# A change to a kernel

A Trainium2 kernel in raw Bass. Each change is traced through the code before it is run; then its result is given, and at the end why.

## The inputs

The reference program's inputs, by name, type and shape:

~~~text
L0_attn_x: float32 [16, 512, 128]
L0_attn_context: float32 [2, 256, 128]
L0_attn_Wqkvu: float32 [512, 128]
L0_attn_bqkvu: float32 [512]
L0_attn_Wout: float32 [128, 128]
L0_attn_bout: float32 [128]
L0_attn_theta: float32 [16, 1, 8]
L0_attn_ln_w: float32 [128]
L0_attn_ln_b: float32 [128]
L0_ffn_gate_weight: float32 [16, 128]
L0_ffn_We_gate: float32 [16, 128, 64]
L0_ffn_We_up: float32 [16, 128, 64]
L0_ffn_We_down: float32 [16, 64, 128]
L0_ffn_Ws_gate: float32 [128, 128]
L0_ffn_Ws_up: float32 [128, 128]
L0_ffn_Ws_down: float32 [128, 128]
L1_attn_ln_scale: float32 [128]
L1_attn_ln_bias: float32 [128]
L1_attn_wq: float32 [128, 128]
L1_attn_wk: float32 [128, 128]
L1_attn_wv: float32 [128, 128]
L1_ffn_w1: float32 [128, 512]
L1_ffn_b1: float32 [512]
L1_ffn_w2: float32 [512, 128]
L1_ffn_b2: float32 [128]
~~~

## The kernel

This version passes the check below. Parts that the changes do not touch are left out, as marked.

~~~python
from contextlib import ExitStack
import numpy as np
import concourse.bass as bass
from concourse import mybir
F32 = mybir.dt.float32
F32R = mybir.dt.float32r
ALU = mybir.AluOpType
ACT = mybir.ActivationFunctionType
AX = mybir.AxisListType
P = 128
NB = 16
N = 512
T = N // P
D = 128
H, DH = 16, 8
E = 16
I_E = 64
TE = E * I_E // P
NT = TE + 1
FT = 4
GRP = 4
HG = H // GRP
EPS = 1e-5
EPS_IN = 1e-6
SM_SCALE = float(D) ** -0.5
BIG_ROUND = 12582912.0
TWO_PI = (6.28125, 0.0019350051879882812, 3.020991e-07)
PI_32 = 3.1415925
class Signal:
    def __init__(self, sem, per, pre=0):
        self.sem, self.per, self.pre = sem, per, pre
    def at(self, i, n):
        return i * self.per + (self.pre + n)
class Chain:
    def __init__(self, eng, sem, per):
        self.eng, self.sem, self.per = eng, sem, per
        self.base, self.n = 0, 0
    def enter(self, turn):
        self.outside = self.base + self.n
        self.base, self.n = turn * self.per + self.outside, 0
    def leave(self, turns):
        assert self.n == self.per, f"chain: {self.n} steps in a turn, {self.per} declared"
        self.base, self.n = self.outside + turns * self.per, 0
    def step(self, ins):
        ins.then_inc(self.sem, 1)
        self.n += 1
    def settle(self):
        self.eng.wait_ge(self.sem, self.base + self.n)
MAX_ROW = 3 * DH
MOE, ATT, MLP = "moe", "att", "mlp"
SLOTS = [(MOE, 0), (MOE, 1), (ATT, 0), (ATT, 1), (MOE, 0), (MOE, 1), (MLP, 0), (MLP, 1)]
NS = len(SLOTS)
TILES = {MOE: NT, ATT: 0, MLP: FT}
def before(q, weight):
    return sum(weight[SLOTS[s % NS][0]] for s in range(q))
G_W = {MOE: NT, ATT: 0, MLP: FT}
U_W = {MOE: NT, ATT: 0, MLP: 0}
C_W = {MOE: TE, ATT: 0, MLP: 0}
D_W = {MOE: NT, ATT: 1, MLP: FT}
M_W = {MOE: 1, ATT: 0, MLP: 0}
A_W = {MOE: 0, ATT: 1, MLP: 0}
N_MOE, N_ATT = before(NS, M_W), before(NS, A_W)
DVE_STEPS = NS + 21 * N_MOE + 4 * N_ATT
POOL_STEPS = NS + 3 * N_ATT
def build_front(nc, weights, x_dram, mid_dram, ident_dram, turns):
    w = weights
    with ExitStack() as ctx:
        def sb(name, shape, dt=F32):
            return ctx.enter_context(nc.sbuf_tensor(name, shape, dt))
        def ps(name, shape):
            return ctx.enter_context(nc.psum_tensor(name, shape, F32))
        def sig(name, per, pre=0):
            return Signal(ctx.enter_context(nc.semaphore(name)), per, pre)
# ... lines 74 to 116 left out
        G = [ps(f"G{k}", [P, T, P]) for k in range(2)]
        U = [ps(f"U{k}", [P, T, P]) for k in range(2)]
        C = ps("C", [P, T, P])
        Y = ps("Y", [P, T, P])
        Z = ps("Z", [P, T, P])
        L = ps("L", [P, T, P])
        KVU = [G[1], U[0], U[1], C]
# ... lines 124 to 163 left out
        dve_own = ctx.enter_context(nc.semaphore("dve_own"))
        pool_own = ctx.enter_context(nc.semaphore("pool_own"))
# ... lines 166 to 173 left out
            def store(i):
                for p in range(2):
                    sp.wait_ge(res_done.sem, res_done.at(i, NS - 2 + p + 1))
                    sp.dma_start(md[i * 2 + p], xw[p][:]).then_inc(stored[p].sem, 16)
# ... lines 178 to 192 left out
            def rsqrt(out, tmp, mean_var, i, ready, n, done):
                pool.wait_ge(ready.sem, ready.at(i, n + 1))
                own.step(nc.gpsimd.tensor_tensor(tmp[:], mean_var[:, :, 1], w["eps"][:], ALU.add))
                own.settle()
                nc.gpsimd.tensor_tensor(out[:], tmp[:], w["minus_half"][:], ALU.pow).then_inc(done.sem, 1)
            def prep(q, i):
                rsqrt(rstd, vpe, mv, i, mv_ready, q, rstd_ready)
# ... lines 200 to 224 left out
            def split_high(q, i):
                act.wait_ge(zT_ready.sem, zT_ready.at(i, q + 1))
                nc.scalar.activation(xh[q % 2][:], Z[:], ACT.Copy).then_inc(xh_ready.sem, 1)
            def logits_half(q, i):
                if SLOTS[q % NS][0] == MOE:
                    u = before(q, M_W)
                    act.wait_ge(logits_ready.sem, logits_ready.at(i, u + 1))
                    nc.scalar.activation(lb[:], L[:, :, E:2 * E], ACT.Copy).then_inc(lb_ready.sem, 1)
            def scores(q, i):
                if SLOTS[q % NS][0] == MOE:
                    u = before(q, M_W)
                    act.wait_ge(lg_ready.sem, lg_ready.at(i, u + 1))
                    nc.scalar.activation(en[:], lg[:], ACT.Exp, scale=-1.0).then_inc(score_ready.sem, 1)
# ... lines 238 to 284 left out
            def step(ins):
                own.step(ins)
            def source(q):
                return xin[q % NS] if q % NS < 2 else xw[q % 2]
            def wait_source(q, i):
                if q % NS < 2:
                    p = q % NS
                    dve.wait_ge(x_loaded[p].sem, x_loaded[p].at(i, 16 * (1 + q // NS)))
                else:
                    dve.wait_ge(res_done.sem, res_done.at(i, q - 1))
            def mean_var(src, st, m):
                for t in range(T):
                    ins = nc.vector.bn_stats(st[:, t], src[:, t])
                step(ins)
            def aggregate(st, m, done):
                own.settle()
                nc.vector.memset(nudge[:], 0.0)
                for t in range(T):
                    ins = nc.vector.bn_aggr(m[:, t], st[:, t])
                ins.then_inc(done.sem, 1)
            def prep_stats(q, i):
                wait_source(q, i)
                mean_var(source(q), stats, mv)
            def prep_aggregate(q, i):
                aggregate(stats, mv, mv_ready)
            def prep_normalise(q, i):
                dve.wait_ge(rstd_ready.sem, rstd_ready.at(i, q + 1))
                for t in range(T):
                    ins = nc.vector.tensor_scalar(z[:, t], source(q)[:, t], mv[:, t, 0:1], rstd[:, t:t + 1],
                                                  ALU.subtract, ALU.mult)
                ins.then_inc(z_ready.sem, 1)
            def prep_split_low(q, i):
                dve.wait_ge(xh_ready.sem, xh_ready.at(i, q + 1))
                nc.vector.tensor_tensor(xl[q % 2][:], Z[:], xh[q % 2][:], ALU.subtract).then_inc(xl_ready.sem, 1)
            def prep_logits(q, i):
                if SLOTS[q % NS][0] == MOE:
                    u = before(q, M_W)
                    dve.wait_ge(lb_ready.sem, lb_ready.at(i, u + 1))
                    nc.vector.tensor_tensor(lg[:], L[:, :, 0:E], lb[:], ALU.add).then_inc(lg_ready.sem, 1)
            def wide(t):
                return t[:].broadcast_to([P, T, E])
            def pick(values, best, mask, pos):
                step(nc.vector.tensor_reduce(best[:], values[:], AX.X, ALU.max))
                own.settle()
                step(nc.vector.tensor_tensor(hit[:], values[:], wide(best), ALU.is_equal))
                own.settle()
                step(nc.vector.tensor_tensor(hit[:], hit[:], w["ramp"][:], ALU.mult))
                own.settle()
                step(nc.vector.tensor_reduce(pos[:], hit[:], AX.X, ALU.max))
                own.settle()
                step(nc.vector.tensor_tensor(mask[:], hit[:], wide(pos), ALU.is_equal))
            def prep_top1(q, i):
                if SLOTS[q % NS][0] == MOE:
                    u = before(q, M_W)
                    dve.wait_ge(score_ready.sem, score_ready.at(i, u + 1))
                    step(nc.vector.tensor_scalar(en[:], en[:], 1.0, None, ALU.add))
                    own.settle()
                    step(nc.vector.reciprocal(sc[:], en[:]))
                    own.settle()
                    pick(sc, m1, first, r1)
            def prep_top2(q, i):
                if SLOTS[q % NS][0] == MOE:
                    own.settle()
                    step(nc.vector.scalar_tensor_tensor(out=rest[:], in0=first[:], scalar=-2.0, in1=sc[:],
                                                        op0=ALU.mult, op1=ALU.add))
                    own.settle()
                    pick(rest, m1, second, r1)
# ... lines 352 to 469 left out
        def _(pe):
            def flat(t):
                return t[:].rearrange("p a b -> p (a b)")
            def transposes(q, i):
                pe.wait_ge(z_ready.sem, z_ready.at(i, q + 1))
                for t in range(T):
                    mm = pe.transpose(Z[:, t], z[:, t], w["ident"][:])
                mm.then_inc(zT_ready.sem, 1)
            def logits(q, i):
                if SLOTS[q % NS][0] == MOE:
                    pe.wait_ge(xl_ready.sem, xl_ready.at(i, q + 1))
                    for t in range(T):
                        pe.matmul(L[:, t, 0:2 * E], xh[q % 2][:, t], w["router"][:], start=True, stop=False,
                                  skip_group_check=True)
                        mm = pe.matmul(L[:, t, 0:2 * E], xl[q % 2][:, t], w["router"][:], start=False, stop=True,
                                       skip_group_check=True)
                    mm.then_inc(logits_ready.sem, 1)
            def product(bank, wh, wl, q):
                a, b = flat(xh[q % 2]), flat(xl[q % 2])
                pe.matmul(flat(bank), wh, a, start=True, stop=False)
                pe.matmul(flat(bank), wl, a, start=False, stop=False)
                return pe.matmul(flat(bank), wh, b, start=False, stop=True)
            def down(hid, wd, first, i, q):
                if first:
                    pe.wait_ge(res_done.sem, res_done.at(i, q))
                for t in range(T):
                    mm = pe.matmul(Y[:, t], hid[:, t], wd, start=(first and t == 0), stop=True,
                                   skip_group_check=True)
                mm.then_inc(down_done.sem, 1)
            transposes(0, 0)
            logits(0, 0)
            with pe.Fori(0, turns) as i:
                for q, (kind, p) in enumerate(SLOTS):
                    g0, u0, c0 = (before(q, x) for x in (G_W, U_W, C_W))
                    pe.wait_ge(xl_ready.sem, xl_ready.at(i, q + 1))
                    if kind == MOE:
                        u = before(q, M_W)
                        def dowN_MOE(n):
                            if n == 0:
                                pe.wait_ge(up_used.sem, up_used.at(i, u0 + 1))
                            else:
                                pe.wait_ge(h_ready.sem, h_ready.at(i, c0 + n))
                            down(h[n % 3], w["wd"][:, n], n == 0, i, q)
                        for n in range(NT):
# ... lines 514 to 524 left out
                            if n >= 1:
# ... lines 526 to 528 left out
                                pe.matmul(flat(C), w["pairs"][:, n - 1], flat(cT[u % 2]), start=True,
                                          stop=True).then_inc(weight_ready.sem, 1)
                            if n == 4:
                                transposes(q + 1, i)
# ... lines 533 to 535 left out
                    elif kind == ATT:
                        a = before(q, A_W)
                        product(G[0], w["wqh"][:], w["wql"][:], q).then_inc(q_mm.sem, 1)
                        for t in range(T):
                            o = flat(KVU[t])[:, 0:3 * D]
                            pe.matmul(o, xh[q % 2][:, t], w["wkvuh"][:], start=True, stop=False)
                            pe.matmul(o, xh[q % 2][:, t], w["wkvul"][:], start=False, stop=False)
                            pe.matmul(o, xl[q % 2][:, t], w["wkvuh"][:], start=False, stop=True).then_inc(kvu_mm.sem, 1)
                        pe.wait_ge(qa_ready.sem, qa_ready.at(i, a + 1))
                        pe.wait_ge(kc_ready.sem, kc_ready.at(i, a + 1))
                        for c in range(2):
                            for t in range(T):
                                mm = pe.matmul(G[0][:, c], kc[:, c, t], kvu[:, t, D:2 * D], start=(t == 0),
                                               stop=(t == T - 1), skip_group_check=True)
                        mm.then_inc(kv_mm.sem, 1)
                        transposes(q + 1, i)
                        pe.wait_ge(qc_ready.sem, qc_ready.at(i, a + 1))
                        pe.wait_ge(kvm_ready.sem, kvm_ready.at(i, a + 1))
                        for t in range(T):
                            for c in range(2):
                                mm = pe.matmul(G[1][:, t], qc[:, c, t], kvm[:, c], start=(c == 0), stop=(c == 1),
                                               skip_group_check=True)
                        mm.then_inc(o_mm.sem, 1)
                        logits(q + 1, i)
                        pe.wait_ge(og_ready.sem, og_ready.at(i, a + 1))
                        for t in range(T):
                            mm = pe.transpose(U[0][:, t], og[:, t], w["ident"][:])
                        mm.then_inc(oT_mm.sem, 1)
                        pe.wait_ge(oT_ready.sem, oT_ready.at(i, a + 1))
                        down(oT, w["wout"][:], True, i, q)
                    else:
                        for n in range(FT):
# ... lines 568 to 573 left out
                            if n == 2:
                                transposes(q + 1, i)
                        pe.wait_ge(act_done.sem, act_done.at(i, g0 + FT))
                        down(h[(FT - 1) % 3], w["w2"][:, FT - 1], False, i, q)
                        logits(q + 1, i)
SCHEDULE = [
    [("qk", 0, 6)], [("ot", -1, 3), ("qk", 0, 7)], [], [("nm", 0, 1)],
    [("ft", -1, 0)], [("ot", 0, 0), ("g", -1, 0)], [("g", -1, 1), ("g", -1, 2)], [("nm", 0, 2), ("xt", 1, 0)],
    [("g", -1, 3), ("qk", 1, 0)], [("ot", 0, 1), ("qk", 1, 1)], [("y", -1, 0)], [("nm", 0, 3), ("qk", 1, 2)],
    [("qk", 1, 3), ("v", 1, 0)], [("ot", 0, 2), ("qk", 1, 4)], [("qk", 1, 5)], [("nm", 1, 0)]]
SMALL = sum(SCHEDULE, [])
STEPS = GRP * T
AHEAD = 5
UNITS = STEPS * HG
BACK_DVE = 2 * (3 + GRP)
BACK_POOL = 2 * 4
def build_back(nc, weights, mid_dram, out_dram, batches):
    w = weights
    with ExitStack() as ctx:
        def sb(name, shape, dt=F32):
            return ctx.enter_context(nc.sbuf_tensor("b_" + name, shape, dt))
        def ps(name, shape=(P, T, P)):
            return ctx.enter_context(nc.psum_tensor("b_" + name, list(shape), F32))
        def sig(name, per):
            return Signal(ctx.enter_context(nc.semaphore("b_" + name)), per)
# ... lines 599 to 601 left out
        xx = [sb(f"xx{p}", [P, T, D]) for p in range(2)]
# ... lines 603 to 605 left out
        qt = [sb(f"qt{g}", [P, T, P], F32R) for g in range(GRP)]
        kt_ = [sb(f"kt{g}", [P, T, P], F32R) for g in range(GRP)]
        kz = [sb(f"kz{g}", [P, HG, T, P], F32R) for g in range(GRP)]
        qm = [sb(f"qm{k}", [P, T, P], F32R) for k in range(2)]
        nm = [sb(f"nm{k}", [P, T, P]) for k in range(2)]
        va = [sb(f"va{p}", [P, T, H, 32]) for p in range(2)]
        pr = [sb(f"pr{k}", [P, HG, N]) for k in range(2)]
        oTs = [sb(f"oTs{k}", [P, T, P]) for k in range(2)]
        rden = sb("rden", [P, T, HG, 1])
        osum = sb("osum", [P, T, D])
        xf = sb("xf", [P, T, D])
# ... lines 617 to 620 left out
        hid = [sb(f"hid{n}", [P, T, P]) for n in range(FT)]
        res = [sb(f"res{p}", [P, T, D]) for p in range(2)]
        nudge = sb("nudge", [P, 1])
        norm = {k: (sb(f"st{k}", [P, T, 6]), sb(f"mv{k}", [P, T, 2]), sb(f"ve{k}", [P, T]), sb(f"rs{k}", [P, T]))
                for k in ("1", "2", "f")}
        ST = [ps(f"ST{k}") for k in range(3)]
        MX = [ps(f"MX{k}") for k in range(2)]
        PV = ps("PV")
        M = [ps(f"M{k}") for k in range(2)]
        loaded = [sig(f"loaded{p}", 16) for p in range(2)]
# ... lines 631 to 635 left out
        zf_ready = sig("zf_ready", 1)
        xn_ready = sig("xn_ready", 1)
        xx_ready = sig("xx_ready", 1)
        xfb_ready = sig("xfb_ready", 1)
        xf_ready = sig("xf_ready", 1)
# ... lines 641 to 644 left out
        cleared = ctx.enter_context(nc.semaphore("b_cleared"))
        scores_mm = sig("scores_mm", UNITS)
        exp_done = sig("exp_done", UNITS)
# ... lines 648 to 650 left out
        max_done = sig("max_done", UNITS)
        per = {"qk": 2 * GRP, "ot": GRP, "nm": GRP, "ft": 1, "g": FT, "y": 1, "xt": 1, "v": 1}
        made = {k: sig(f"made_{k}", n) for k, n in per.items()}
        used = {k: sig(f"used_{k}", n) for k, n in per.items()}
        dve_own = ctx.enter_context(nc.semaphore("b_dve_own"))
        pool_own = ctx.enter_context(nc.semaphore("b_pool_own"))
        md = mid_dram.rearrange("b (p t) d -> b p t d", p=P)
        od = out_dram.rearrange("b (p t) d -> b p t d", p=P)
        class Batch:
            def __init__(self, turn, off):
                self.turn, self.off = turn, off
                self.parity = off % 2
                known = isinstance(turn, int)
                self.exists = not known or 0 <= 2 * turn + off < batches
            def __add__(self, k):
                return Batch(self.turn, self.off + k)
            @property
            def number(self):
                return self.turn * 2 + self.off
            def at(self, signal, n):
                return self.turn * (2 * signal.per) + (self.off * signal.per + n)
            def at_own(self, signal, n):
                return self.turn * signal.per + ((self.off - self.parity) // 2 * signal.per + n)
        def bank_of(name, n):
            return M[[(a, c) for a, _, c in SMALL].index((name, n)) % 2]
        def program(eng, batch_steps, chain=None):
            for off in (-1, 0, 1):
                batch_steps(Batch(0, off))
            last = batches // 2 - 1
            if last > 1:
                with eng.Fori(1, last) as i:
                    if chain:
                        chain.enter(i - 1)
                    batch_steps(Batch(i, 0))
                    batch_steps(Batch(i, 1))
                    if chain:
                        chain.leave(last - 1)
            for off in (0, 1, 2):
                batch_steps(Batch(last, off))
        block = ctx.enter_context(nc.Block())
        @block.sync
        def _(sp):
            def spread_keys(B, g):
                if not B.exists:
                    return
                sp.wait_ge(used["qk"].sem, B.at(used["qk"], 2 * g + 1))
                if isinstance(B.turn, int) and B.number == 0:
                    sp.wait_ge(cleared, g + 1)
                else:
                    sp.wait_ge(scores_mm.sem, (B + -1).at(scores_mm, (g + 1) * T * HG))
                for j in range(HG):
                    rows = slice(32 * j, 32 * j + 32)
                    sp.dma_start(kz[g][rows, j].bitcast(F32), kt_[g][rows].bitcast(F32)).then_inc(spread[g].sem, 16)
            def batch_steps(B):
                nxt, prv = B + 1, B + -1
                if nxt.exists:
                    p = nxt.parity
                    if not isinstance(nxt.turn, int) or nxt.number >= 2:
                        sp.wait_ge(xx_ready.sem, B.at(xx_ready, 0))
                    sp.dma_start(x[p][:], md[nxt.number]).then_inc(loaded[p].sem, 16)
                spread_keys(B, GRP - 1)
                spread_keys(nxt, 0)
                if prv.exists:
                    p = prv.parity
                    sp.wait_ge(used["y"].sem, prv.at(used["y"], 1))
                    sp.dma_start(od[prv.number], res[p][:]).then_inc(stored[p].sem, 16)
                for g in range(1, GRP - 1):
                    spread_keys(nxt, g)
            program(sp, batch_steps)
            for p in range(2):
                sp.wait_ge(stored[p].sem, 16 * (batches // 2))
        @block.gpsimd
        def _(pool):
            own = Chain(pool, pool_own, BACK_POOL)
            def rsqrt(k, B, eps):
                _, mv, ve, rs = norm[k]
                pool.wait_ge(mv_ready[k].sem, B.at(mv_ready[k], 1))
                own.step(nc.gpsimd.tensor_tensor(ve[:], mv[:, :, 1], w[eps][:], ALU.add))
                own.settle()
                nc.gpsimd.tensor_tensor(rs[:], ve[:], w["minus_half"][:], ALU.pow).then_inc(rs_ready[k].sem, 1)
            def batch_steps(B):
                nxt, prv = B + 1, B + -1
                if nxt.exists:
                    rsqrt("1", nxt, "eps")
                    rsqrt("2", nxt, "eps_in")
                if prv.exists:
                    rsqrt("f", prv, "eps")
                if nxt.exists:
                    pool.wait_ge(z2_ready.sem, nxt.at(z2_ready, 1))
                    own.step(nc.gpsimd.tensor_tensor(xn[:], z[:], w["lns"][:], ALU.mult))
                    own.settle()
                    nc.gpsimd.tensor_tensor(xn[:], xn[:], w["lnsb"][:], ALU.add).then_inc(xn_ready.sem, 1)
                    pool.wait_ge(xn_ready.sem, nxt.at(xn_ready, 1))
                    nc.gpsimd.tensor_tensor(xx[nxt.parity][:], x[nxt.parity][:], xn[:],
                                            ALU.add).then_inc(xx_ready.sem, 1)
                if prv.exists:
                    nc.gpsimd.tensor_tensor(xfb[:], xf[:], w["b2h"][:], ALU.add).then_inc(xfb_ready.sem, 1)
            for g in range(GRP):
                nc.gpsimd.memset(kz[g][:].bitcast(F32), 0.0).then_inc(cleared, 1)
            for p in range(2):
                own.step(nc.gpsimd.memset(va[p][:], 0.0))
# ... lines 752 to 756 left out
        def _(act):
            def small(B, name, n):
                if not B.exists:
                    return
                p = B.parity
                act.wait_ge(made[name].sem, B.at(made[name], n + 1))
                m = bank_of(name, n)
                if name == "qk":
                    if not isinstance(B.turn, int) or B.number * 2 * GRP + n >= 2:
                        act.wait_ge(used["qk"].sem, B.at(used["qk"], n - 1))
                    if n % 2 == 1:
                        ins = nc.scalar.activation(part[0][:], m[:], ACT.Copy, scale=w["keep"][:, 0:1])
                    else:
                        ins = nc.scalar.activation(part[1][:], m[:], ACT.Identity, scale=w["keep"][:, 2:3],
                                                   bias=w["keep"][:, 4:5])
                    ins.then_inc(part_ready.sem, 1)
                elif name == "xt":
                    nc.scalar.activation(xh[p][:], m[:], ACT.Copy).then_inc(xh_ready.sem, 1)
                elif name == "ft":
                    nc.scalar.activation(fh[:], m[:], ACT.Copy).then_inc(fh_ready.sem, 1)
                elif name == "v":
                    nc.scalar.activation(va[p][:, :, :, 0:DH], m[:].rearrange("p t (h e) -> p t h e", h=H),
                                         ACT.Copy).then_inc(used["v"].sem, 1)
                elif name == "g":
                    nc.scalar.activation(hid[n][:], m[:], ACT.Relu, bias=w["b1"][:, n:n + 1]).then_inc(used["g"].sem, 1)
            def weights_out(B, g):
                if B.exists:
                    act.wait_ge(pv_mm.sem, B.at(pv_mm, T * (g + 1)))
                    nc.scalar.activation(oTs[g % 2][:], PV[:], ACT.Copy).then_inc(pv_out.sem, 1)
            def batch_steps(B):
                nxt, prv = B + 1, B + -1
                for k in range(STEPS):
                    for j in range(HG):
                        if B.exists:
                            u = k * HG + j
                            act.wait_ge(scores_mm.sem, B.at(scores_mm, u + 1))
                            if j == 0 and (k >= 2 or not isinstance(B.turn, int) or B.number > 0):
                                act.wait_ge(pv_mm.sem, B.at(pv_mm, k - 1))
                            nc.scalar.activation(pr[k % 2][:, j], ST[u % 3][:].rearrange("p a b -> p (a b)"),
                                                 ACT.Exp, scale=SM_SCALE).then_inc(exp_done.sem, 1)
                        if j == 1 and k % T == 0:
                            if k == 0:
                                weights_out(prv, GRP - 1)
                            else:
                                weights_out(B, k // T - 1)
                        if j == 1:
                            for name, rel, n in SCHEDULE[k]:
                                if name not in ("ot", "nm", "y"):
                                    small(B + rel, name, n)
            program(act, batch_steps)
        @block.vector
        def _(dve):
            own = Chain(dve, dve_own, BACK_DVE)
            def stats(k, src):
                st, mv, _, _ = norm[k]
                for t in range(T):
                    ins = nc.vector.bn_stats(st[:, t], src[:, t])
                own.step(ins)
                own.settle()
                nc.vector.memset(nudge[:], 0.0)
                for t in range(T):
                    ins = nc.vector.bn_aggr(mv[:, t], st[:, t])
                ins.then_inc(mv_ready[k].sem, 1)
            def normalise(k, out, src, B, done):
                _, mv, _, rs = norm[k]
                dve.wait_ge(rs_ready[k].sem, B.at(rs_ready[k], 1))
                for t in range(T):
                    ins = nc.vector.tensor_scalar(out[:, t], src[:, t], mv[:, t, 0:1], rs[:, t:t + 1],
                                                  ALU.subtract, ALU.mult)
                ins.then_inc(done.sem, 1)
            def small(B, name, n):
                if not B.exists:
                    return
                p = B.parity
                m = bank_of(name, n)
                if name == "qk":
                    dve.wait_ge(part_ready.sem, B.at(part_ready, n + 1))
                    out, c = (kt_ if n % 2 == 0 else qt)[n // 2], 3 if n % 2 == 0 else 1
                    if n % 2 == 0 and (not isinstance(B.turn, int) or B.number > 0):
                        dve.wait_ge(spread[n // 2].sem, B.at(spread[n // 2], 0))
                    nc.vector.scalar_tensor_tensor(out=out[:], in0=m[:], scalar=w["keep"][:, c:c + 1],
                                                   in1=part[1 - n % 2][:], op0=ALU.mult,
                                                   op1=ALU.add).then_inc(used["qk"].sem, 1)
                elif name == "xt":
                    dve.wait_ge(xh_ready.sem, B.at(xh_ready, 1))
                    nc.vector.tensor_tensor(xl[p][:], m[:], xh[p][:], ALU.subtract).then_inc(used["xt"].sem, 1)
                elif name == "ft":
                    dve.wait_ge(fh_ready.sem, B.at(fh_ready, 1))
                    nc.vector.tensor_tensor(fl[:], m[:], fh[:], ALU.subtract).then_inc(used["ft"].sem, 1)
                elif name == "nm":
                    dve.wait_ge(made["nm"].sem, B.at(made["nm"], n + 1))
                    nc.vector.tensor_tensor(qm[n % 2][:], qt[n][:], m[:], ALU.subtract).then_inc(used["nm"].sem, 1)
                elif name == "ot":
                    dve.wait_ge(made["ot"].sem, B.at(made["ot"], n + 1))
                    if n > 0 or not isinstance(B.turn, int) or B.number > 0:
                        dve.wait_ge(used["ot"].sem, B.at(used["ot"], n))
                    o = m[:].rearrange("p t (j r) -> p t j r", j=HG)
                    own.step(nc.vector.reciprocal(rden[:], o[:, :, :, DH:DH + 1]))
                    own.settle()
                    for t in range(T):
                        ins = nc.vector.tensor_tensor(
                            osum[:, t, n * HG * DH:(n + 1) * HG * DH].rearrange("p (j e) -> p j e", j=HG),
                            o[:, t, :, 0:DH], rden[:, t].broadcast_to([P, HG, DH]), ALU.mult)
                    ins.then_inc(used["ot"].sem, 1)
                elif name == "y":
                    dve.wait_ge(made["y"].sem, B.at(made["y"], 1))
                    dve.wait_ge(xfb_ready.sem, B.at(xfb_ready, 1))
                    if not isinstance(B.turn, int) or B.number >= 2:
                        dve.wait_ge(stored[p].sem, B.at_own(stored[p], 0))
                    nc.vector.scalar_tensor_tensor(out=res[p][:], in0=m[:], scalar=0.5, in1=xfb[:], op0=ALU.mult,
                                                   op1=ALU.add).then_inc(used["y"].sem, 1)
            def side(B, k):
                nxt, prv = B + 1, B + -1
                if k == 0 and nxt.exists:
                    p = nxt.parity
                    dve.wait_ge(loaded[p].sem, nxt.at_own(loaded[p], 16))
                    stats("1", x[p])
                if k == 1 and nxt.exists:
                    normalise("1", z, x[nxt.parity], nxt, z1_ready)
                if k == 2 and nxt.exists:
                    dve.wait_ge(z1_ready.sem, nxt.at(z1_ready, 1))
                    stats("2", z)
                if k == 2 and prv.exists:
                    dve.wait_ge(used["ot"].sem, prv.at(used["ot"], GRP))
                    dve.wait_ge(xx_ready.sem, prv.at(xx_ready, 1))
                    if not isinstance(prv.turn, int) or prv.number >= 1:
                        dve.wait_ge(xfb_ready.sem, prv.at(xfb_ready, 0))
                    nc.vector.tensor_tensor(xf[:], osum[:], xx[prv.parity][:], ALU.add).then_inc(xf_ready.sem, 1)
                    dve.wait_ge(xf_ready.sem, prv.at(xf_ready, 1))
                    stats("f", xf)
                if k == 3 and nxt.exists:
                    normalise("2", z, z, nxt, z2_ready)
                if k == 3 and prv.exists:
                    normalise("f", zf, xf, prv, zf_ready)
            def maximum(B, u):
                g, j, t = u // (HG * T), u // T % HG, u % T
                dve.wait_ge(first_mm.sem, B.at(first_mm, u + 1))
                c = 32 * j + MAX_ROW
                nc.vector.tensor_reduce(nm[g % 2][:, t, c:c + 1], MX[u % 2][:].rearrange("p a b -> p (a b)"), AX.X,
                                        ALU.max).then_inc(max_done.sem, 1)
            def batch_steps(B):
                for k in range(STEPS):
                    C, s = (B, k + AHEAD) if k + AHEAD < STEPS else (B + 1, k + AHEAD - STEPS)
                    if C.exists:
                        for t in range(T):
                            maximum(C, s * T + t)
                    for name, rel, n in SCHEDULE[k]:
                        if name not in ("v", "g"):
                            small(B + rel, name, n)
                    side(B, k)
# ... lines 907 to 911 left out
        def _(pe):
            def flat(t):
                return t[:].rearrange("p a b -> p (a b)")
            def product(bank, wh, wl, a, b):
                pe.matmul(flat(bank), wh, flat(a), start=True, stop=False)
                pe.matmul(flat(bank), wl, flat(a), start=False, stop=False)
                return pe.matmul(flat(bank), wh, flat(b), start=False, stop=True)
            def small(B, name, n):
                if not B.exists:
                    return
                p = B.parity
                pos = [(a, c) for a, _, c in SMALL].index((name, n))
                m = M[pos % 2]
                here = B + -SMALL[pos][1]
                for back in range(2, len(SMALL), 2):
                    before_name, before_rel, before_n = SMALL[pos - back]
                    other = here + (before_rel - (1 if pos < back else 0))
                    if other.exists:
                        pe.wait_ge(used[before_name].sem, other.at(used[before_name], before_n + 1))
                        break
                if name == "qk":
                    g = n // 2
                    pe.wait_ge(used["xt"].sem, B.at(used["xt"], 1))
                    r = "kr" if n % 2 == 0 else "qr"
                    mm = product(m, w[r + "h"][:, g], w[r + "l"][:, g], xh[p], xl[p])
                elif name == "xt":
                    pe.wait_ge(xn_ready.sem, B.at(xn_ready, 1))
                    for t in range(T):
                        mm = pe.transpose(m[:, t], xn[:, t], w["ident"][:])
                elif name == "ft":
                    pe.wait_ge(zf_ready.sem, B.at(zf_ready, 1))
                    for t in range(T):
                        mm = pe.transpose(m[:, t], zf[:, t], w["ident"][:])
                elif name == "v":
                    pe.wait_ge(used["xt"].sem, B.at(used["xt"], 1))
                    for t in range(T):
                        pe.matmul(m[:, t], xh[p][:, t], w["wvh"][:], start=True, stop=False, skip_group_check=True)
                        pe.matmul(m[:, t], xh[p][:, t], w["wvl"][:], start=False, stop=False, skip_group_check=True)
                        mm = pe.matmul(m[:, t], xl[p][:, t], w["wvh"][:], start=False, stop=True,
                                       skip_group_check=True)
                elif name == "nm":
                    pe.wait_ge(max_done.sem, B.at(max_done, (n + 1) * HG * T))
                    for t in range(T):
                        mm = pe.transpose(m[:, t], nm[n % 2][:, t], w["ident"][:])
                elif name == "ot":
                    pe.wait_ge(pv_out.sem, B.at(pv_out, n + 1))
                    for t in range(T):
                        mm = pe.transpose(m[:, t], oTs[n % 2][:, t], w["ident"][:])
                elif name == "g":
                    pe.wait_ge(used["ft"].sem, B.at(used["ft"], 1))
                    mm = product(m, w["w1h"][:, n], w["w1l"][:, n], fh, fl)
                else:
                    pe.wait_ge(used["g"].sem, B.at(used["g"], FT))
                    for t in range(T):
                        for f in range(FT):
                            mm = pe.matmul(m[:, t], hid[f][:, t], w["w2"][:, f], start=(f == 0), stop=(f == FT - 1),
                                           skip_group_check=True)
                mm.then_inc(made[name].sem, 1)
            def scores(B, k, j):
                g, u = k // T, k * HG + j
                if k % T == 0 and j == 0:
                    pe.wait_ge(used["nm"].sem, B.at(used["nm"], g + 1))
                if u >= 3:
                    pe.wait_ge(exp_done.sem, B.at(exp_done, u - 2))
                elif not isinstance(B.turn, int) or B.number > 0:
                    last = max(v for v in range(UNITS) if v % 3 == u % 3)
                    pe.wait_ge(exp_done.sem, B.at(exp_done, last + 1 - UNITS))
                pe.matmul(flat(ST[u % 3]), kz[g][:, j, k % T], flat(qm[g % 2]), start=True,
                          stop=True).then_inc(scores_mm.sem, 1)
            def first_scores(B, s, t):
                u = s * T + t
                g, j = u // (HG * T), u // T % HG
                if t == 0 and j == 0:
                    pe.wait_ge(spread[g].sem, B.at(spread[g], 16 * HG))
                    pe.wait_ge(used["qk"].sem, B.at(used["qk"], 2 * g + 2))
                if u >= 2 or not isinstance(B.turn, int) or B.number > 0:
                    pe.wait_ge(max_done.sem, B.at(max_done, u - 1))
                pe.matmul(flat(MX[u % 2]), qt[g][:, t], kz[g][:, j].rearrange("p a b -> p (a b)"), start=True,
                          stop=True).then_inc(first_mm.sem, 1)
            def weighted(B, k):
                if not B.exists:
                    return
                g, kt = k // T, k % T
                pe.wait_ge(exp_done.sem, B.at(exp_done, HG * (k + 1)))
                if kt == 0:
                    if g == 0:
                        pe.wait_ge(used["v"].sem, B.at(used["v"], 1))
                    if g > 0 or not isinstance(B.turn, int) or B.number > 0:
                        pe.wait_ge(pv_out.sem, B.at(pv_out, g))
                for j in range(HG):
                    mm = pe.matmul(flat(PV)[32 * j:32 * j + 32], va[B.parity][:, kt, g * HG + j], pr[k % 2][:, j],
                                   start=(kt == 0), stop=(kt == T - 1), skip_group_check=True)
                mm.then_inc(pv_mm.sem, 1)
            def batch_steps(B):
                for k in range(STEPS):
                    C, s = (B, k + AHEAD) if k + AHEAD < STEPS else (B + 1, k + AHEAD - STEPS)
                    for j in range(HG):
                        if B.exists:
                            scores(B, k, j)
                        if C.exists:
                            first_scores(C, s, j)
                        if j == 0:
                            if k == 0:
                                weighted(B + -1, STEPS - 1)
                            else:
                                weighted(B, k - 1)
                        if j == 1:
                            for name, rel, n in SCHEDULE[k]:
                                small(B + rel, name, n)
            program(pe, batch_steps)
def split(nc, own, raw, high, low):
    own.step(nc.vector.tensor_copy(high, raw))
    own.settle()
    own.step(nc.vector.tensor_tensor(low, raw, high, ALU.subtract))
BACK_WEIGHTS = ("ident", "b1", "b2h", "w2", "lns", "lnsb", "keep", "w1h", "w1l", "qrh", "qrl", "krh", "krl", "wvh",
                "wvl", "minus_half", "eps", "eps_in")
def build_weights(nc, front, back, a):
    w, wanted = {}, {}
    def sb(name, shape, dt=F32):
        wanted[name] = (shape, dt)
# ... lines 1032 to 1048 left out
    for name, (shape, _) in plain.items():
# ... lines 1050 to 1066 left out
    for scope, keep in ((back, True), (front, False)):
        for name, (shape, dt) in wanted.items():
            if (name in BACK_WEIGHTS) == keep:
                w[name] = scope.enter_context(nc.sbuf_tensor("w_" + name, shape, dt))
    with ExitStack() as tmp:
        def scratch(name, shape, dt=F32):
            return tmp.enter_context(nc.sbuf_tensor("t_" + name, shape, dt))
# ... lines 1074 to 1082 left out
        loaded = tmp.enter_context(nc.semaphore("w_loaded"))
        angle_ready = tmp.enter_context(nc.semaphore("w_angle"))
        table_ready = tmp.enter_context(nc.semaphore("w_table"))
        dve_own = tmp.enter_context(nc.semaphore("w_dve"))
# ... lines 1087 to 1108 left out
        def _(sp):
            for k, (dst, src) in enumerate(loads):
                sp.dma_start(dst, src).then_inc(loaded, 16)
# ... lines 1112 to 1146 left out
        def _(act):
            n = 0
            for m in "tc":
                for f in ("sin", "cos"):
                    n += 1
                    act.wait_ge(angle_ready, n)
                    nc.scalar.activation(w[f"{f}_{m}"][:], angle[m, f][:], ACT.Sin).then_inc(table_ready, 1)
# ... lines 1154 to 1156 left out
    def rows(v, n=T):
        v = np.asarray(v).reshape(-1)
        return np.ascontiguousarray(np.broadcast_to(v, (P, n) + v.shape))
# ... lines 1160 to 1165 left out
    pos = (T * tok[:, None] + np.arange(T)[None, :]).astype(f)
# ... lines 1167 to 1200 left out
def kernel(**inputs):
# ... lines 1202 to 1205 left out
    for name, a in lay_out(inputs).items():
        a = np.ascontiguousarray(a)
        arrays[f"in_{name}"] = a
        args[name] = nc.dram_tensor(f"in_{name}", a.shape, mybir.dt.from_np(a.dtype), kind="ExternalInput").ap()
    shape = arrays["in_x"].shape
    assert shape == (NB, N, D)
    mid = nc.dram_tensor("mid", shape, F32, kind="Internal").ap()
    out = nc.dram_tensor("out", shape, F32, kind="ExternalOutput").ap()
# ... lines 1214 to 1221 left out
~~~

## The check

Each version is built for the chip and then run in the instruction-level simulator with its race detector on. The run must end, and the outputs must be finite and agree with the reference within bounds. A version can fail by a data race, a semaphore race, a deadlock, NaN or inf, wrong values, a read of memory that it has not written, or a refusal by the build. The simulator fills memory that was never written with NaN and refuses most reads of bytes that still belong to an earlier tile.

## Change 1, to the kernel above

~~~diff
--- before.py
+++ after.py
@@ -578,13 +578,15 @@
                         logits(q + 1, i)
 SCHEDULE = [
     [("qk", 0, 6)], [("ot", -1, 3), ("qk", 0, 7)], [], [("nm", 0, 1)],
-    [("ft", -1, 0)], [("ot", 0, 0), ("g", -1, 0)], [("g", -1, 1), ("g", -1, 2)], [("nm", 0, 2), ("xt", 1, 0)],
-    [("g", -1, 3), ("qk", 1, 0)], [("ot", 0, 1), ("qk", 1, 1)], [("y", -1, 0)], [("nm", 0, 3), ("qk", 1, 2)],
-    [("qk", 1, 3), ("v", 1, 0)], [("ot", 0, 2), ("qk", 1, 4)], [("qk", 1, 5)], [("nm", 1, 0)]]
+    [], [("ot", 0, 0)], [("ft", -1, 0)], [("nm", 0, 2), ("xt", 1, 0)],
+    [("qk", 1, 0), ("v", 1, 0)], [("ot", 0, 1), ("qk", 1, 1), ("g", -1, 0)], [("g", -1, 1), ("g", -1, 2)],
+    [("nm", 0, 3), ("qk", 1, 2)], [("qk", 1, 3), ("g", -1, 3)], [("ot", 0, 2), ("qk", 1, 4)], [("y", -1, 0)],
+    [("qk", 1, 5), ("nm", 1, 0)]]
 SMALL = sum(SCHEDULE, [])
 STEPS = GRP * T
 AHEAD = 5
 UNITS = STEPS * HG
+ST_BANKS, MX_BANKS = 2, 3
 BACK_DVE = 2 * (3 + GRP)
 BACK_POOL = 2 * 4
 def build_back(nc, weights, mid_dram, out_dram, batches):
@@ -623,8 +625,8 @@
         nudge = sb("nudge", [P, 1])
         norm = {k: (sb(f"st{k}", [P, T, 6]), sb(f"mv{k}", [P, T, 2]), sb(f"ve{k}", [P, T]), sb(f"rs{k}", [P, T]))
                 for k in ("1", "2", "f")}
-        ST = [ps(f"ST{k}") for k in range(3)]
-        MX = [ps(f"MX{k}") for k in range(2)]
+        ST = [ps(f"ST{k}") for k in range(ST_BANKS)]
+        MX = [ps(f"MX{k}") for k in range(MX_BANKS)]
         PV = ps("PV")
         M = [ps(f"M{k}") for k in range(2)]
         loaded = [sig(f"loaded{p}", 16) for p in range(2)]
@@ -732,6 +734,13 @@
                 nxt, prv = B + 1, B + -1
                 if nxt.exists:
                     rsqrt("1", nxt, "eps")
+                if prv.exists:
+                    pool.wait_ge(used["ot"].sem, prv.at(used["ot"], GRP))
+                    if not isinstance(prv.turn, int) or prv.number >= 1:
+                        pool.wait_ge(xfb_ready.sem, prv.at(xfb_ready, 0))
+                        pool.wait_ge(zf_ready.sem, prv.at(zf_ready, 0))
+                    nc.gpsimd.tensor_tensor(xf[:], osum[:], xx[prv.parity][:], ALU.add).then_inc(xf_ready.sem, 1)
+                if nxt.exists:
                     rsqrt("2", nxt, "eps_in")
                 if prv.exists:
                     rsqrt("f", prv, "eps")
@@ -744,6 +753,7 @@
                     nc.gpsimd.tensor_tensor(xx[nxt.parity][:], x[nxt.parity][:], xn[:],
                                             ALU.add).then_inc(xx_ready.sem, 1)
                 if prv.exists:
+                    pool.wait_ge(xf_ready.sem, prv.at(xf_ready, 1))
                     nc.gpsimd.tensor_tensor(xfb[:], xf[:], w["b2h"][:], ALU.add).then_inc(xfb_ready.sem, 1)
             for g in range(GRP):
                 nc.gpsimd.memset(kz[g][:].bitcast(F32), 0.0).then_inc(cleared, 1)
@@ -792,7 +802,7 @@
                             act.wait_ge(scores_mm.sem, B.at(scores_mm, u + 1))
                             if j == 0 and (k >= 2 or not isinstance(B.turn, int) or B.number > 0):
                                 act.wait_ge(pv_mm.sem, B.at(pv_mm, k - 1))
-                            nc.scalar.activation(pr[k % 2][:, j], ST[u % 3][:].rearrange("p a b -> p (a b)"),
+                            nc.scalar.activation(pr[k % 2][:, j], ST[u % ST_BANKS][:].rearrange("p a b -> p (a b)"),
                                                  ACT.Exp, scale=SM_SCALE).then_inc(exp_done.sem, 1)
                         if j == 1 and k % T == 0:
                             if k == 0:
@@ -851,6 +861,8 @@
                     if n > 0 or not isinstance(B.turn, int) or B.number > 0:
                         dve.wait_ge(used["ot"].sem, B.at(used["ot"], n))
                     o = m[:].rearrange("p t (j r) -> p t j r", j=HG)
+                    if n == 0 and (not isinstance(B.turn, int) or B.number > 0):
+                        dve.wait_ge(xf_ready.sem, B.at(xf_ready, 0))
                     own.step(nc.vector.reciprocal(rden[:], o[:, :, :, DH:DH + 1]))
                     own.settle()
                     for t in range(T):
@@ -876,23 +888,18 @@
                 if k == 2 and nxt.exists:
                     dve.wait_ge(z1_ready.sem, nxt.at(z1_ready, 1))
                     stats("2", z)
-                if k == 2 and prv.exists:
-                    dve.wait_ge(used["ot"].sem, prv.at(used["ot"], GRP))
-                    dve.wait_ge(xx_ready.sem, prv.at(xx_ready, 1))
-                    if not isinstance(prv.turn, int) or prv.number >= 1:
-                        dve.wait_ge(xfb_ready.sem, prv.at(xfb_ready, 0))
-                    nc.vector.tensor_tensor(xf[:], osum[:], xx[prv.parity][:], ALU.add).then_inc(xf_ready.sem, 1)
+                if k == 3 and prv.exists:
                     dve.wait_ge(xf_ready.sem, prv.at(xf_ready, 1))
                     stats("f", xf)
-                if k == 3 and nxt.exists:
+                if k == 4 and nxt.exists:
                     normalise("2", z, z, nxt, z2_ready)
-                if k == 3 and prv.exists:
+                if k == 5 and prv.exists:
                     normalise("f", zf, xf, prv, zf_ready)
             def maximum(B, u):
                 g, j, t = u // (HG * T), u // T % HG, u % T
                 dve.wait_ge(first_mm.sem, B.at(first_mm, u + 1))
                 c = 32 * j + MAX_ROW
-                nc.vector.tensor_reduce(nm[g % 2][:, t, c:c + 1], MX[u % 2][:].rearrange("p a b -> p (a b)"), AX.X,
+                nc.vector.tensor_reduce(nm[g % 2][:, t, c:c + 1], MX[u % MX_BANKS][:].rearrange("p a b -> p (a b)"), AX.X,
                                         ALU.max).then_inc(max_done.sem, 1)
             def batch_steps(B):
                 for k in range(STEPS):
@@ -916,12 +923,7 @@
                 pe.matmul(flat(bank), wh, flat(a), start=True, stop=False)
                 pe.matmul(flat(bank), wl, flat(a), start=False, stop=False)
                 return pe.matmul(flat(bank), wh, flat(b), start=False, stop=True)
-            def small(B, name, n):
-                if not B.exists:
-                    return
-                p = B.parity
-                pos = [(a, c) for a, _, c in SMALL].index((name, n))
-                m = M[pos % 2]
+            def wait_small_bank(B, pos):
                 here = B + -SMALL[pos][1]
                 for back in range(2, len(SMALL), 2):
                     before_name, before_rel, before_n = SMALL[pos - back]
@@ -929,6 +931,25 @@
                     if other.exists:
                         pe.wait_ge(used[before_name].sem, other.at(used[before_name], before_n + 1))
                         break
+            def mlp_out(B, t):
+                if not B.exists:
+                    return
+                m = bank_of("y", 0)
+                if t == 0:
+                    wait_small_bank(B, SMALL.index(("y", -1, 0)))
+                    pe.wait_ge(used["g"].sem, B.at(used["g"], FT))
+                for f in range(FT):
+                    mm = pe.matmul(m[:, t], hid[f][:, t], w["w2"][:, f], start=(f == 0), stop=(f == FT - 1),
+                                   skip_group_check=True)
+                if t == T - 1:
+                    mm.then_inc(made["y"].sem, 1)
+            def small(B, name, n):
+                if not B.exists:
+                    return
+                p = B.parity
+                pos = [(a, c) for a, _, c in SMALL].index((name, n))
+                m = M[pos % 2]
+                wait_small_bank(B, pos)
                 if name == "qk":
                     g = n // 2
                     pe.wait_ge(used["xt"].sem, B.at(used["xt"], 1))
@@ -957,26 +978,22 @@
                     pe.wait_ge(pv_out.sem, B.at(pv_out, n + 1))
                     for t in range(T):
                         mm = pe.transpose(m[:, t], oTs[n % 2][:, t], w["ident"][:])
-                elif name == "g":
+                else:
                     pe.wait_ge(used["ft"].sem, B.at(used["ft"], 1))
                     mm = product(m, w["w1h"][:, n], w["w1l"][:, n], fh, fl)
-                else:
-                    pe.wait_ge(used["g"].sem, B.at(used["g"], FT))
-                    for t in range(T):
-                        for f in range(FT):
-                            mm = pe.matmul(m[:, t], hid[f][:, t], w["w2"][:, f], start=(f == 0), stop=(f == FT - 1),
-                                           skip_group_check=True)
                 mm.then_inc(made[name].sem, 1)
+            def wait_bank(B, u, done, banks):
+                if u >= banks:
+                    pe.wait_ge(done.sem, B.at(done, u - banks + 1))
+                elif not isinstance(B.turn, int) or B.number > 0:
+                    last = max(v for v in range(UNITS) if v % banks == u % banks)
+                    pe.wait_ge(done.sem, B.at(done, last + 1 - UNITS))
             def scores(B, k, j):
                 g, u = k // T, k * HG + j
                 if k % T == 0 and j == 0:
                     pe.wait_ge(used["nm"].sem, B.at(used["nm"], g + 1))
-                if u >= 3:
-                    pe.wait_ge(exp_done.sem, B.at(exp_done, u - 2))
-                elif not isinstance(B.turn, int) or B.number > 0:
-                    last = max(v for v in range(UNITS) if v % 3 == u % 3)
-                    pe.wait_ge(exp_done.sem, B.at(exp_done, last + 1 - UNITS))
-                pe.matmul(flat(ST[u % 3]), kz[g][:, j, k % T], flat(qm[g % 2]), start=True,
+                wait_bank(B, u, exp_done, ST_BANKS)
+                pe.matmul(flat(ST[u % ST_BANKS]), kz[g][:, j, k % T], flat(qm[g % 2]), start=True,
                           stop=True).then_inc(scores_mm.sem, 1)
             def first_scores(B, s, t):
                 u = s * T + t
@@ -984,9 +1001,8 @@
                 if t == 0 and j == 0:
                     pe.wait_ge(spread[g].sem, B.at(spread[g], 16 * HG))
                     pe.wait_ge(used["qk"].sem, B.at(used["qk"], 2 * g + 2))
-                if u >= 2 or not isinstance(B.turn, int) or B.number > 0:
-                    pe.wait_ge(max_done.sem, B.at(max_done, u - 1))
-                pe.matmul(flat(MX[u % 2]), qt[g][:, t], kz[g][:, j].rearrange("p a b -> p (a b)"), start=True,
+                wait_bank(B, u, max_done, MX_BANKS)
+                pe.matmul(flat(MX[u % MX_BANKS]), qt[g][:, t], kz[g][:, j].rearrange("p a b -> p (a b)"), start=True,
                           stop=True).then_inc(first_mm.sem, 1)
             def weighted(B, k):
                 if not B.exists:
@@ -1015,7 +1031,9 @@
                                 weighted(B + -1, STEPS - 1)
                             else:
                                 weighted(B, k - 1)
-                        if j == 1:
+                        if ("y", -1, 0) in SCHEDULE[k]:
+                            mlp_out(B + -1, j)
+                        elif j == 1:
                             for name, rel, n in SCHEDULE[k]:
                                 small(B + rel, name, n)
             program(pe, batch_steps)
~~~

### Trace

**Step 1. Inventory, in diff order.**
- `SCHEDULE`: same 24 small items, moved between the 16 steps; k=9 now holds three. Touches `M[0]`, `M[1]`, `made`, `used`.
- `ST_BANKS, MX_BANKS = 2, 3`: the PSUM split for `ST` and `MX`, formerly 3 and 2.
- Pool `batch_steps`: makes `xf` from `osum` and `xx` between `rsqrt("1")` and `rsqrt("2")`; new waits on `used["ot"]`, `xfb_ready`, `zf_ready`; increments `xf_ready`.
- Pool `xfb`: new wait on `xf_ready`.
- ACT exp: index `u % ST_BANKS`.
- DVE `ot`: for n == 0 a new wait on `xf_ready`.
- DVE `side`: the `xf` add goes, with its waits on `used["ot"]`, `xx_ready`, `xfb_ready`. `stats("f")` moves to k=3, `normalise("2")` to k=4, `normalise("f")` to k=5.
- DVE `maximum`: index `u % MX_BANKS`.
- PE: `wait_small_bank` split out; `mlp_out` does `y` one t per j; `wait_bank` replaces the written-out bank waits.

**Step 2. PSUM space and bank reuse.** The banks are 2 + 3 + 1 + 2 = 8 of 2 KiB each, as before. For `MX`, u=3 waits for `max_done` ≥ 1, so unit 0 has left bank 0. At a batch's first trip u=0 gives last=63 and a wait for 64 − 64 = 0 beyond the previous total, so unit 63, also in bank 0, is reduced. For u=1, last=61 and the count is −2, which covers unit 61. For `ST`, u=2 waits for `exp_done` ≥ 1; u=0 has last=62, count −1. The reader indices use the same constants. The ring is sound.

**Step 3. Does Pool's `xf` see a finished `xx` now that the `xx_ready` wait is gone?** In step B, `prv` = B−1, whose `xx` was written on Pool in step B−2. For B=15, `xx` of batch 14 was issued in step 13. In step 14 `rsqrt("1", 15)` issues a later Pool instruction and `own.settle()` waits for it, on a strict FIFO engine. The Trainium skill warns that consecutive Pool instructions are no barrier between the Q7 cores, but both instructions here use the same partitions per core, and several completed waits lie between. All operands are SBUF, legal for GpSimd. `xx[nxt.parity]` is the same buffer as `xx[prv.parity]`; its overwrite comes after `rsqrt("f")`, whose `mv_ready` follows DVE's `dve.wait_ge(xf_ready.sem, prv.at(xf_ready, 1))`. That wait closes the write-after-read.

**Step 4. `osum`, `xf`, `xfb`, `zf`.** The writer of `osum` for n == 0 waits for `xf_ready` at B.at(0), that is, batches 0 to B−1: Pool's read is over. `xf` is overwritten only after `zf_ready` and `xfb_ready` of the previous batch. `xfb` is overwritten after `rsqrt("f")` in step B, and DVE reached that `mv_ready` at k=3, past `y` at k=14 of step B−1. No open read remains here.

**Step 5. Can Pool and DVE wait on each other?** Pool's `xf` needs `ot` 3, which DVE does at k=1. DVE needs `rs_ready["1"]` at k=1, which Pool issues before `xf`. DVE's k=3 waits for `xf_ready`; Pool then wants `mv_ready["2"]` from k=2, then `mv_ready["f"]` from k=3, then `z2_ready` from k=4. DVE's k=4 and k=5 need `rs_ready` 2 and f, both issued by then. This pair moves.

**Step 6. The item list and banks.** By position: 0 qk6, 1 ot3, 2 qk7, 3 nm1, 4 ot0, 5 ft, 6 nm2, 7 xt, 8 qk0, 9 v, 10 ot1, 11 qk1, 12 g0, 13 g1, 14 g2, 15 nm3, 16 qk2, 17 qk3, 18 g3, 19 ot2, 20 qk4, 21 y, 22 qk5, 23 nm0. Even positions use `M[0]`, odd ones `M[1]`. At k=9 lie positions 10, 11 and 12, so `M[0]` is used twice in one step, by ot1 and by g0. The former schedule never had more than two items in a step.

**Step 7. Can PE get through k=9?** PE's loop is per j: `scores(B, k, j)`, `first_scores(C, s, j)`, then at `if j == 0` `weighted`, and at j == 1 all the smalls. Take B=1, the first step in which g of `prv` exists (batch 0). At k=9, k + AHEAD = 14 < 16, so C=B and s=14.

PE issues `first_scores` for u=56 (j=0) and u=57 (j=1), then the smalls. ot1 issues and increments `made["ot"]`; qk1 issues. Then g0 enters `wait_small_bank` with pos=12: back=2 gives `SMALL[10]` = ("ot", 0, 1); `here` is batch 0 plus 1 = batch 1; `other` = batch 1, which exists. PE waits for `used["ot"]` at B.at(used["ot"], 2) = 4 + 2 = 6.

**Step 8. Who supplies the sixth `used["ot"]`?** Only DVE's `ot` branch, with `ins.then_inc(used["ot"].sem, 1)`, for batch 1, n=1, in DVE's k=9. DVE's step opens with

`for t in range(T): maximum(C, s * T + t)`

and only then runs the smalls. At k=9 these are u=56, 57, 58, 59. `maximum(B, 58)` does `dve.wait_ge(first_mm.sem, B.at(first_mm, u + 1))`, a count of 64 + 59 = 123. The increment for u=58 comes from PE's `first_scores(C, 14, 2)` at k=9, j=2, which lies behind g0 on PE's in-order stream.

So PE at j=1 waits for DVE's ot1, and DVE, ahead of ot1, waits for PE's j=2. Could a third engine break it? `used["ot"]` has no other printed increment, nor has `first_mm`. The extra `MX` bank does not help, since DVE lacks a score that was never issued. The cycle is closed.

**Step 9. Does B=0 already meet it?** In step B=0, `prv` does not exist, so `small` returns for g0 before any wait. The stop is therefore at batch 1, k=9, on every schedule.

**Step 10. The other steps.** At k=8, v waits for `used["xt"]`, done by DVE at k=7. At k=10, g1 waits for qk1 and g2 for g0, both of k=9. At k=12, qk3 waits for nm3 (k=11) and g3 for qk2 (k=11). At k=14, `mlp_out` waits for ot2 (k=13) and all g (k=12). At k=15, nm0 waits for y (k=14). Only k=9 has a bank predecessor in its own step.

**Step 11. Weighing.** The `xf` move and the bank rings hold. No race is seen in the stretch before batch 1, k=9. The certain fault is the PE–DVE cycle on `used["ot"]` and `first_mm`. The forecast is that the run stops in the back part's second batch, with PE and DVE waiting for each other.

Verdict before the run: it deadlocks (chance of passing: 3 in 100).

### Result

The version deadlocked.

~~~text
DeadlockException: Deadlock detected!
simulate(): machine quiescent with 11 timeline(s) still parked — deadlock:
  Core 0: PE waits for DVE, DVE waits for PE.
  The program has branches, so an instruction said to be still to come may never run.
  Core 0: PE is stuck at I-7707 (EventSemaphore, just before kernel.py:923): b_used_ot (Sem188) is 5 and must be >= 6. DVE I-5513 (TensorTensor, kernel.py:869) would add 1, but comes 7 instructions after I-5503, where DVE is stuck; 18 more instructions would add to it.
  Core 0: DVE is stuck at I-5503 (TensorReduce, kernel.py:902): b_first_mm (Sem177) is 122 and must be >= 123. PE I-7714 (Matmult, kernel.py:1005) would add 1, but comes 5 instructions after I-7707, where PE is stuck; 261 more instructions would add to it.
  Core 0: ACT is stuck at I-3820 (Activation, kernel.py:791): b_made_g (Sem183) is 0 and must be >= 1. PE I-7710 (Matmult, kernel.py:925) would add 1, but comes 3 instructions after I-7707, where PE is stuck; 23 more instructions would add
~~~

## Trying a fix

Steps 7 and 8 found this. PE at `I-7707` needs `b_used_ot` 6 for `g` 0's bank; DVE at `I-5503` needs `b_first_mm` 123 before `ot` 1. ACT's missing `b_made_g` follows. `g` 0 must leave step 9 without changing the order.

~~~diff
--- before.py
+++ after.py
@@ -580,5 +580,5 @@
     [("qk", 0, 6)], [("ot", -1, 3), ("qk", 0, 7)], [], [("nm", 0, 1)],
     [], [("ot", 0, 0)], [("ft", -1, 0)], [("nm", 0, 2), ("xt", 1, 0)],
-    [("qk", 1, 0), ("v", 1, 0)], [("ot", 0, 1), ("qk", 1, 1), ("g", -1, 0)], [("g", -1, 1), ("g", -1, 2)],
+    [("qk", 1, 0), ("v", 1, 0)], [("ot", 0, 1), ("qk", 1, 1)], [("g", -1, 0), ("g", -1, 1), ("g", -1, 2)],
     [("nm", 0, 3), ("qk", 1, 2)], [("qk", 1, 3), ("g", -1, 3)], [("ot", 0, 2), ("qk", 1, 4)], [("y", -1, 0)],
     [("qk", 1, 5), ("nm", 1, 0)]]
~~~

PE now issues all four first scores of k=9 before it waits for `ot` 1, so DVE can reach that item. All 24 positions and bank parities stay. At k=10 `g` 2 waits for `g` 0 in its own step, but ACT frees that bank after `scores` j=1, already issued, without DVE. The remaining risk is a race in the moved `xf` work or a later wait hidden by this deadlock; the printed waits appear to cover both. Chance of passing: 88 in 100.

The patched version passed the check.

The run confirms that moving `("g", -1, 0)` to k=10 cures the deadlock and hides no later failure in the simulator; the patched version was not run on a chip. It adds no semaphore wait and gives up only the placement of `g` 0 at k=9; the bank split and the `xf` move stay. Running PE's small items after its j=3 scores would be another place to mend, untried.

## Why change 1 failed

The rule is that two in-order streams must not each wait for work that the other has queued behind its own wait. It comes from the code and the message. Before the change, every step had at most two items, so the same-bank predecessor, two positions back, fell in an earlier step, though the loop order of DVE and PE was the same. A chip would hang too: the Trainium skill's page on debugging hangs lists unsatisfiable semaphore waits as a cause (not run).

The trace in hindsight. The forecast before the first run was right, and by the right cause. Steps 6 to 8 decided it and hold, and step 9 put the stop at the right batch. One count rested on a left-out line: the 64 in step 8 is the per-batch count of `first_mm`, whose declaration is not printed; the message bears it out.

That run did not test steps 2 to 5 beyond the point of the stop. The patched version keeps the bank rings and the `xf` move, and so supports those steps in the simulator. It also shows that three items in one step, with a same-bank pair among them, are not a fault in themselves: at k=10 the bank of `g` 0 is freed by ACT, which needs nothing that PE issues later in the step.

To carry over. When items are moved in a static schedule whose two banks alternate by position, check that no step holds an item and its same-bank predecessor, if the consumer frees the bank only after work the producer issues later in that step.
